# A change to a kernel

A Trainium2 kernel in Tile for eight cores. Each change is traced through the code before it is run; then its result is given, and at the end why.

## The inputs

From the reference program:

~~~python
kernel_name = 'mk_sandwich_d1_jaxref_r4_623ace'
~~~

The reference program's inputs, by name, type and shape, before any split over the cores:

~~~text
L0_attn_x: bfloat16 [2, 2048, 256]
L0_attn_ln1_g: bfloat16 [256]
L0_attn_ln1_b: bfloat16 [256]
L0_attn_ln2_g: bfloat16 [256]
L0_attn_ln2_b: bfloat16 [256]
L0_attn_time_decay: bfloat16 [256]
L0_attn_time_first: bfloat16 [256]
L0_attn_time_mix_k: bfloat16 [256]
L0_attn_time_mix_v: bfloat16 [256]
L0_attn_time_mix_r: bfloat16 [256]
L0_attn_att_Wk: bfloat16 [256, 256]
L0_attn_att_Wv: bfloat16 [256, 256]
L0_attn_att_Wr: bfloat16 [256, 256]
L0_attn_att_Wo: bfloat16 [256, 256]
L0_attn_cm_k: bfloat16 [256]
L0_attn_cm_r: bfloat16 [256]
L0_attn_ffn_Wk: bfloat16 [1024, 256]
L0_attn_ffn_Wr: bfloat16 [256, 256]
L0_attn_ffn_Wv: bfloat16 [256, 1024]
L0_ffn_ln1_g: bfloat16 [256]
L0_ffn_ln1_b: bfloat16 [256]
L0_ffn_ln2_g: bfloat16 [256]
L0_ffn_ln2_b: bfloat16 [256]
L0_ffn_Wq: bfloat16 [256, 256]
L0_ffn_Wk: bfloat16 [256, 256]
L0_ffn_Wv: bfloat16 [256, 256]
L0_ffn_Wo: bfloat16 [256, 256]
L0_ffn_Wg: bfloat16 [256, 8]
L0_ffn_W1: bfloat16 [8, 256, 1024]
L0_ffn_b1: bfloat16 [8, 1024]
L0_ffn_W2: bfloat16 [8, 1024, 256]
L0_ffn_b2: bfloat16 [8, 256]
~~~

## The kernel

This version passes the check below. Parts that the changes do not touch are left out, as marked.

~~~python
import contextlib
import math
import ml_dtypes
import numpy as np
from concourse import bass, mybir
F = mybir.dt.float32
HB = mybir.dt.bfloat16
FH = mybir.dt.float16
AF = mybir.ActivationFunctionType
ALU = mybir.AluOpType
AX = mybir.AxisListType
PSUM = bass.MemoryType.PSUM
EPS = 1e-5
GAMMA = 3.4
L_LO, L_HI = 1e-28, 1e30
NEG = -1e38
LS, LS_LN = 2.0 ** -40, -40 * math.log(2.0)
def input_shard_spec():
    return {}
def _tables():
    tab = np.zeros((8, 26), np.float32)
    for pid in range(8):
        b, r = divmod(pid, 4)
        for R in range(8):
# ... lines 25 to 32 left out
def kernel(tc, ins, outs):
    nc = tc.nc
    out = outs[0]
    A = lambda n: ins["L0_attn_" + n]
    B = lambda n: ins["L0_ffn_" + n]
    ALL = [list(range(8))]
    V, S, G, T, SY = nc.vector, nc.scalar, nc.gpsimd, nc.tensor, nc.sync
# ... lines 40 to 49 left out
    with tc.tile_pool(name="cp", bufs=1) as cp, contextlib.ExitStack() as _stk:
        astk = contextlib.ExitStack()
        ap = astk.enter_context(tc.tile_pool(name="ap", bufs=1))
        xf = A("x")[:, :, :].rearrange("b t c -> (b t) c")
        def wload(name, src, eng, rows, pool=cp):
            t = pool.tile([128, rows // 128, src.shape[1]], HB, name=name)
            eng.dma_start(out=t[:], in_=src[:, :].rearrange("(n p) c -> p n c", p=128))
            return t
        identb = cp.tile([128, 128], HB, name="identb")
        S.dma_start(out=identb[:], in_=c_eyeb[:, :])
# ... lines 60 to 63 left out
        xo = cp.tile([128, 4, 256], HB, name="xo")
        xh = cp.tile([2, 256], HB, name="xh")
        SY.dma_start(out=xo[:], in_=xf[bass.ds(pid * 512, 512), :].rearrange("(n p) c -> p n c", p=128))
        ph = (pid * 512 + 4095) & 4095
        ph2 = (pid * 512 + 4094) & 4095
        SY.dma_start(out=xh[0:1, :], in_=xf[bass.ds(ph, 1), :])
        SY.dma_start(out=xh[1:2, :], in_=xf[bass.ds(ph2, 1), :])
        tab = cp.tile([128, 26], F, name="tab")
        perm = cp.tile([2, 2], HB, name="perm")
        SY.dma_start(out=perm[:], in_=c_perm[:, :])
        SY.dma_start(out=tab[:], in_=c_tab[bass.ds(pid, 1), :].to_broadcast([128, 26]))
        prow = cp.tile([7, 256], HB, name="prow")
        prow2 = cp.tile([8, 256], HB, name="prow2")
# ... lines 77 to 84 left out
        iota = ap.tile([128, 513], F, name="iota")
        SY.dma_start(out=iota[:], in_=c_iota[:, :].to_broadcast([128, 513]))
# ... lines 87 to 90 left out
        ind8t = cp.tile([128, 8], HB, name="ind8t")
        SY.dma_start(out=ind8t[:], in_=c_ind8[:, :])
# ... lines 93 to 95 left out
        wo = wload("wo", B("Wo"), SY, 256)
        wg = wload("wg", B("Wg"), SY, 256)
        b1r = cp.tile([64, 128], HB, name="b1r")
        SY.dma_start(out=b1r[:], in_=B("b1")[:, :].rearrange("e (n f) -> (e n) f", f=128))
        b2t = cp.tile([8, 256], HB, name="b2t")
        SY.dma_start(out=b2t[:], in_=B("b2")[:, :])
        y = cp.tile([128, 4, 256], F, name="y")
        z0 = cp.tile([128, 4, 256], F, name="z0")
        hmask, hneg = tab[:, 24:25], tab[:, 25:26]
        def bn(pool, src, n, P=128, tag=""):
            mv = pool.tile([P, n, 2], F, name="mv" + tag)
            for i in range(n):
                st = pool.tile([P, 6], F, name="st" + tag, bufs=4)
                V.bn_stats(st[:], src(i))
                V.bn_aggr(mv[:, i, :], st[:])
            return mv
        def rstd(pool, mv, n, scale, bias, P=128, tag=""):
            r = pool.tile([P, n], F, name="rs" + tag)
            S.activation(r[:], mv[:, :, 1], AF.Ln, scale=scale, bias=bcol(bias)[:P, :])
            S.activation(r[:], r[:], AF.Exp, scale=-0.5)
            return r
        bc = {}
        def bcol(v):
            if v not in bc:
                t = cp.tile([128, 1], F, name="bc%d" % len(bc))
                V.memset(t[:], v)
                bc[v] = t
            return bc[v]
# ... lines 124 to 130 left out
        onesb = cp.tile([128, 128], HB, name="onesb")
        V.memset(onesb[:], 1.0)
        Kt = cp.tile([128, 8, 512], FH, name="Kt")
        Qt = cp.tile([128, 8, 512], FH, name="Qt")
        wz = ap.tile([128, 512], HB, name="wz")
        V.memset(wz[:], 0.0)
        Va = cp.tile([128, 8, 4, 2, 32], FH, name="Va")
# ... lines 138 to 142 left out
        with astk, tc.tile_pool(name="aps", bufs=1, space=PSUM) as pp:
            def tp():
                return pp.tile([128, 2, 512], FH, name="tp", bufs=2)
            def mm():
                return pp.tile([128, 512], F, name="mm", bufs=4)
            identh = cp.tile([128, 128], FH, name="identh")
# ... lines 149 to 154 left out
            def parts(mvx, sx, n, P, tag):
                nm = ap.tile([P, n], F, name="nm" + tag)
                V.scalar_tensor_tensor(nm[:], mvx[:, :, 0], -1.0, sx[:], op0=ALU.mult, op1=ALU.mult)
                res = []
                for q, src in enumerate((sx, nm)):
                    hb = ap.tile([P, n], HB, name="hb%d%s" % (q, tag))
                    lo = ap.tile([P, n], F, name="lo%d%s" % (q, tag))
                    V.tensor_copy(hb[:], src[:])
                    V.tensor_sub(lo[:], src[:], hb[:])
                    res += [src, lo]
                return res
            pk = parts(mv, s2, 4, 128, "a")
            pkh = parts(mvh, s2h, 1, 2, "h")
            dg = ap.tile([128, 4, 4, 128], HB, name="dg")
# ... lines 169 to 171 left out
            dgh = ap.tile([2, 4, 2], HB, name="dgh")
            for q in range(4):
                V.tensor_scalar(dgh[:, q, :], perm[:], pkh[q][:, 0:1], None, op0=ALU.mult)
            ptp = pp.tile([128, 2, 16], HB, name="sm", bufs=1)
            for ct in range(2):
                T.transpose(ptp[:, ct, 0:7], prow[:, ct * 128:(ct + 1) * 128], identb[:7, :7])
            pT = cp.tile([128, 2, 16], F, name="pT")
            pT2 = cp.tile([128, 2, 8], F, name="pT2")
            V.tensor_copy(pT[:, :, 0:7], ptp[:, :, 0:7])
            par = lambda i, ct: pT[:, ct, i:i + 1] if i < 7 else pT2[:, ct, i - 7:i - 6]
            wdec = cp.tile([128, 2], F, name="wdec")
# ... lines 183 to 185 left out
            uc = cp.tile([128, 2], F, name="uc")
            V.tensor_scalar(uc[:], pT[:, :, 6], C1, None, op0=ALU.add)
            zps = [mm(), mm()]
            zph = pp.tile([128, 2, 2], F, name="sm", bufs=1)
# ... lines 190 to 197 left out
            iw = ap.tile([128, 2, 513], F, name="iw")
            for ot in range(2):
                S.activation(iw[:, ot], iota[:], AF.Copy, scale=wdec[:, ot:ot + 1])
            def wT(dst_fn, src, nrow, ncol):
                for ct in range(ncol):
                    for r0 in range(0, nrow, 4):
                        n = min(4, nrow - r0)
                        t = pp.tile([128, 512], HB, name="tw", bufs=2, tag="tp")
                        for r in range(n):
                            T.transpose(t[:, r * 128:(r + 1) * 128], src[:, r0 + r, ct * 128:(ct + 1) * 128], identb[:])
                        dst_fn(ct, r0 * 128, n * 128, t)
            wT3 = ap.tile([128, 3, 2, 256], HB, name="wT3")
            for j, wr_ in enumerate((wk_r, wv_r, wr_r)):
                wT(lambda ct, o, n, t, j=j: S.copy(wT3[:, j, ct, :], t[:, :256]), wr_, 2, 2)
            xaT = ap.tile([128, 2, 514], F, name="xaT")
# ... lines 213 to 217 left out
            df = ap.tile([128, 2, 513], F, name="df")
            x32 = ap.tile([128, 2, 2, 513], F, name="x32")
            xhi = ap.tile([128, 3, 2, 513], FH, name="xhi")
            xlo = ap.tile([128, 2, 2, 513], FH, name="xlo")
# ... lines 222 to 228 left out
            kS = ap.tile([128, 2, 513], F, name="kS")
            vS = ap.tile([128, 2, 513], F, name="vS")
            er = ap.tile([128, 2, 513], F, name="er")
            psh = pp.tile([128, 6], F, name="sm", bufs=1)
# ... lines 233 to 256 left out
            wps = pp.tile([128, 512], F, name="wps", bufs=1)
            for _ in range(30):
                T.matmul(wps[:], lhsT=wz[:, 0:128], rhs=wz[:], start=True, stop=True)
            st = ap.tile([128, 3, 2, 513], F, name="st")
# ... lines 261 to 267 left out
            e1 = ap.tile([128, 2, 511], F, name="e1")
            e2 = ap.tile([128, 2, 511], F, name="e2")
            e2v = ap.tile([128, 2, 511], F, name="e2v")
# ... lines 271 to 281 left out
            sm = ap.tile([128, 3, 2], F, name="smr")
            V.tensor_copy(sm[:], st[:, :, :, 512])
            sall = ap.tile([128, 8, 3, 2], F, name="sall")
            with tc.collective(replica_groups=ALL, shared_outs=[sall[:]], sems=1) as cc:
                cc.remote_dma_broadcast_einops(sall[:].rearrange("p r s o -> p r (s o)"), sm[:].rearrange("p s o -> p (s o)"),
                                               remote_sem=cc.sems[0], repeat="R p f -> S p R f")
                cc.wait_inc(cc.sems[0], 16, acquire=[sall[:]])
            m1 = ap.tile([128, 2, 513], F, name="m1")
            E2 = ap.tile([128, 2, 513], F, name="E2")
# ... lines 291 to 302 left out
            cw = ap.tile([128, 2, 8], F, name="cw")
            for ot in range(2):
                V.scalar_tensor_tensor(cw[:, ot, :], tab[:, 0:8], wdec[:, ot:ot + 1], tab[:, 16:24], op0=ALU.mult, op1=ALU.add)
            pall = ap.tile([128, 2, 8], F, name="pall")
            V.tensor_add(pall[:], cw[:], sall[:, :, 2, :].rearrange("p r o -> p o r"))
            pm = ap.tile([128, 2], F, name="pm")
# ... lines 309 to 315 left out
            ab = ap.tile([128, 2, 2], F, name="ab")
            V.tensor_mul(pall[:], pall[:], tab[:, 8:16].unsqueeze(1).to_broadcast([128, 2, 8]))
            for s_ in range(2):
                abx = ap.tile([128, 2, 8], F, name="abx", bufs=2)
                V.tensor_mul(abx[:], pall[:], sall[:, :, s_, :].rearrange("p r o -> p o r"))
                V.reduce_sum(ab[:, s_, :], abx[:], axis=AX.X)
            rw = ap.tile([128, 2, 513], FH, name="rw")
# ... lines 323 to 329 left out
            ptp2 = pp.tile([128, 2, 8], HB, name="sm", bufs=1)
# ... lines 331 to 334 left out
            b1p = pp.tile([128, 64], HB, name="tw", bufs=2, tag="tp")
            T.transpose(b1p[:], b1r[:], identb[:64, :64])
            b1T = cp.tile([128, 64], F, name="b1T")
            V.tensor_copy(b1T[:], b1p[:])
            woT = ap.tile([128, 2, 256], HB, name="woT")
            wT(lambda ct, o, n, t: S.copy(woT[:, ct, o:o + n], t[:, :n]), wo_r, 2, 2)
            fkT = ap.tile([128, 2, 1024], HB, name="fkT")
            wT(lambda ct, o, n, t: S.mul(fkT[:, ct, o:o + n], t[:, :n], 0.0625), fk_r, 8, 2)
            frT = ap.tile([128, 2, 256], HB, name="frT")
            wT(lambda ct, o, n, t: S.copy(frT[:, ct, o:o + n], t[:, :n]), fr_r, 2, 2)
            fvT = ap.tile([128, 8, 256], HB, name="fvT")
            c256 = ap.tile([128, 1], F, name="c256")
# ... lines 347 to 349 left out
            x0h = ap.tile([2, 256], F, name="x0h")
            nm1 = ap.tile([128, 4], F, name="nm1")
            nm1h = ap.tile([2, 1], F, name="nm1h")
# ... lines 353 to 356 left out
            x0b = ap.tile([128, 2, 4, 256], FH, name="x0b")
# ... lines 358 to 361 left out
            x1h = ap.tile([1, 256], F, name="x1h")
# ... lines 363 to 378 left out
            nm2 = ap.tile([128, 4], F, name="nm2")
            V.scalar_tensor_tensor(nm2[:], mv2[:, :, 0], -1.0, t2[:], op0=ALU.mult, op1=ALU.mult)
            z2 = ap.tile([128, 4, 256], FH, name="zz")
            z2h = ap.tile([1, 256], FH, name="z2h")
# ... lines 383 to 390 left out
            xcT = ap.tile([128, 2, 513], FH, name="xcT")
            zt = tp()
            zth = pp.tile([128, 2, 2], FH, name="sm", bufs=1)
# ... lines 394 to 404 left out
            df2 = ap.tile([128, 2, 512], FH, name="df2")
            xk2 = ap.tile([128, 2, 512], FH, name="xk2")
            xr2 = ap.tile([128, 2, 512], FH, name="xr2")
# ... lines 408 to 414 left out
            kk = ap.tile([128, 8, 512], FH, name="kk")
            for h in range(8):
# ... lines 417 to 419 left out
                rl = ap.tile([128, 512], F, name="rl", bufs=3)
# ... lines 421 to 425 left out
            sg = ap.tile([128, 4, 256], F, name="sg")
# ... lines 427 to 441 left out
            def rsm(mvx, i, scale, bias, tag):
                r = ap.tile([128, 2, 2], F, name="rm" + tag, bufs=2)
                S.activation(r[:, 0], mvx[:, i:i + 2, 1], AF.Ln, scale=scale, bias=bcol(bias)[:, :])
                S.activation(r[:, 0], r[:, 0], AF.Exp, scale=-0.5)
                V.scalar_tensor_tensor(r[:, 1], mvx[:, i:i + 2, 0], -1.0, r[:, 0], op0=ALU.mult, op1=ALU.mult)
                return r
            z4 = ap.tile([128, 4, 256], FH, name="zz")
            mv3 = ap.tile([128, 4, 2], F, name="mv3")
            mv4 = ap.tile([128, 4, 2], F, name="mv4")
            for i in range(0, 4, 2):
                for k in (i, i + 1):
                    bst = ap.tile([128, 6], F, name="bst", bufs=4)
# ... lines 454 to 456 left out
                for k in (i, i + 1):
                    S.activation(x2[:, k, :], x2[:, k, :], AF.Identity, scale=r[:, 0, k - i:k - i + 1], bias=r[:, 1, k - i:k - i + 1])
                    V.tensor_add(y[:, k, :], x2[:, k, :], xo[:, k, :])
                    bst = ap.tile([128, 6], F, name="bst", bufs=4)
# ... lines 461 to 468 left out
            wkg = ap.tile([128, 2, 256], FH, name="wkg")
# ... lines 470 to 475 left out
            zT = ap.tile([128, 2, 512], FH, name="zT")
            hT = ap.tile([128, 2, 512], FH, name="hT")
# ... lines 478 to 480 left out
            ks = ap.tile([128, 2, 512], FH, name="ks")
            qs = ap.tile([128, 2, 512], FH, name="qs")
            sqk = ap.tile([128, 2, 512], HB, name="sqk")
            sqq = ap.tile([128, 2, 512], HB, name="sqq")
            vs = ap.tile([128, 8, 4, 32], FH, name="vs")
            sak = ap.tile([128, 2], F, name="sak")
            sakb = ap.tile([128, 2], HB, name="sakb")
# ... lines 488 to 499 left out
            for i in range(4):
# ... lines 501 to 503 left out
                src = ps[:, :256].rearrange("p (h s d) -> p s h d", h=2, s=8)
                V.tensor_copy(vs[:, :, i, :].rearrange("p s (h d) -> p s h d", h=2), src)
            nk = ap.tile([8, 2], F, name="nk")
            cs = ap.tile([8, 2, 512], F, name="cs")
            csh = ap.tile([8, 2, 512], FH, name="csh")
            V.tensor_copy(sakb[:], sak[:])
            psn = pp.tile([128, 2], F, name="sm", bufs=1)
            T.matmul(psn[0:8, :], lhsT=ind8t[:], rhs=sakb[:], start=True, stop=True)
            V.tensor_scalar(nk[:], psn[0:8, :], GAMMA * GAMMA / (512.0 * 16.0), None, op0=ALU.mult)
            for hl in range(2):
                ps = mm()
                T.matmul(ps[0:8, :], lhsT=ind8t[:], rhs=sqq[:, hl, :], start=True, stop=True)
                S.activation(cs[:, hl, :], ps[0:8, :], AF.Ln, scale=nk[:, hl:hl + 1], bias=bcol(1e-12)[0:8, :])
                S.activation(csh[:, hl, :], cs[:, hl, :], AF.Exp, scale=0.5)
            Vr = cp.tile([128, 8, 4, 32], FH, name="Vr")
            with tc.collective(replica_groups=ALL, shared_outs=[Kt[:], Qt[:], Vr[:]], sems=3) as cc:
                def send(dst, row, n, src, sem):
                    for hl in range(2):
                        for base in (0, 64):
                            o = base + 32 * hl + row
                            cc.remote_dma_broadcast_einops(dst[o:o + n], src[:, hl, :], remote_sem=cc.sems[sem],
                                                           rearrange="R (S d) t -> S d R t", sizes=dict(d=n))
                send(Kt, 0, 16, ks, 0)
                send(Qt, 0, 16, qs, 1)
                send(Qt, 16, 1, csh, 1)
                cc.remote_dma_broadcast_einops(Vr[:], vs[:], remote_sem=cc.sems[2], rearrange="R p S i c -> S p R i c")
                cc.wait_inc(cc.sems[0], 64, acquire=[Kt[:]])
                cc.wait_inc(cc.sems[1], 128, acquire=[Qt[:]])
                cc.wait_inc(cc.sems[2], 16, acquire=[Vr[:]])
        wp = _stk.enter_context(tc.tile_pool(name="wp", bufs=1))
        w1 = wp.tile([128, 8, 2, 1024], HB, name="w1")
        w2 = wp.tile([128, 8, 8, 256], HB, name="w2")
        for e in range(8):
            G.dma_start(out=w1[:, e], in_=B("W1")[e, :, :].rearrange("(n p) f -> p n f", p=128))
            G.dma_start(out=w2[:, e], in_=B("W2")[e, :, :].rearrange("(n p) d -> p n d", p=128))
        V.tensor_copy(Va[:, :, :, :, 0:16], Vr[:].rearrange("p r i (h d) -> p r i h d", h=2))
        onesh = wp.tile([128, 1], FH, name="onesh")
        V.memset(onesh[:], 1.0)
        of = out[:, :, :].rearrange("b t c -> (b t) c")
        def attend(bp, good):
            pools = []
            def ms(dt=F):
                return pools[-1].tile([128, 512], dt, name="ms" if dt == F else "mh", bufs=2 if len(pools) == 1 else 8, tag="ms")
            def warm():
                if len(pools) == 1:
                    T.matmul(ms()[:], lhsT=w1[:, 0, 0, 0:128], rhs=w1[:, 0, 0, 0:512], start=True, stop=True)
            def post(rd, acc):
                last = rd == 3
                ac = bp.tile([64, 8, 128], F, name="ac", bufs=2)
                for b in range(2):
                    V.tensor_copy(ac[:, 4 * b:4 * b + 4, :], acc[64 * b:64 * b + 64, :].rearrange("p (r t) -> p r t", r=4))
                cl = bp.tile([128, 2, 2, 128], F, name="cl", bufs=2)
                with tc.collective(replica_groups=ALL, shared_outs=[cl[:]], sems=1) as cc:
                    for s_ in range(2):
                        for hl in range(2):
                            o = 32 * hl + 16 * s_
                            cc.remote_dma_broadcast_einops(cl[:, s_, hl, :], ac[o:o + 16], remote_sem=cc.sems[0],
                                                           rearrange="R d S t -> S (R d) t")
                    cc.wait_inc(cc.sems[0], 64, acquire=[cl[:]])
                yield 2
                rc = bp.tile([128, 2, 128], F, name="rc", bufs=2)
                V.tensor_scalar(rc[:], cl[:, 1], L_LO, None, op0=ALU.max)
                V.reciprocal(rc[:], rc[:])
                cn = bp.tile([128, 2, 128], FH, name="cn", bufs=2)
                V.tensor_mul(cn[:], cl[:, 0], rc[:])
                yield 3
                xb = bp.tile([128, 256], F, name="xb", bufs=2)
                ps = ms()
                for hl in range(2):
                    T.matmul(ps[:, :256], lhsT=cn[:, hl, :], rhs=wo[:, hl, :], start=hl == 0, stop=hl == 1)
                V.tensor_add(xb[:], ps[:, :256], z0[:, rd, :])
                mv = bn(bp, lambda i: xb[:], 1, tag="e")
                warm()
                yield 1
                t6 = rstd(bp, mv, 1, 1.0, EPS, tag="e")
                z5 = bp.tile([128, 256], FH, name="z5", bufs=2)
                V.tensor_scalar(z5[:], xb[:], mv[:, 0, 0:1], t6[:], op0=ALU.subtract, op1=ALU.mult)
                warm()
                yield 1
                warm()
                yield 1
                zt = ms(FH)
                xt = bp.tile([128, 2, 128], FH, name="xt", bufs=2)
                for ct in range(2):
                    T.transpose(zt[:, ct * 128:(ct + 1) * 128], z5[:, ct * 128:(ct + 1) * 128], identh[:])
                for ct in range(2):
                    V.tensor_scalar(xt[:, ct, :], zt[:, ct * 128:(ct + 1) * 128], par(13, ct), par(14, ct), op0=ALU.mult, op1=ALU.add)
                warm()
                yield 1
                lg = ms()
                for ct in range(2):
                    T.matmul(lg[:, 0:8], lhsT=xt[:, ct, :], rhs=wg[:, ct, :], start=ct == 0, stop=ct == 1)
                lgs = bp.tile([128, 8], F, name="lgs", bufs=2)
                srt = bp.tile([128, 8], F, name="srt", bufs=2)
                wt = bp.tile([128, 8], F, name="wt", bufs=2)
                ws = bp.tile([128, 1], F, name="ws", bufs=2)
                V.tensor_copy(lgs[:], lg[:, 0:8])
                V.max(srt[:], lgs[:])
                V.tensor_scalar(wt[:], lgs[:], srt[:, 0:1], None, op0=ALU.subtract)
                hp = bp.tile([128, 64, 128], FH, name="hp", bufs=2)
                h1 = bp.tile([128, 64, 128], FH, name="h1", bufs=1)
                for f4 in range(16):
                    ps = ms()[:].rearrange("p (k t) -> p k t", k=4)
                    for k in range(4):
                        e, f = divmod(4 * f4 + k, 8)
                        for ct in range(2):
                            T.matmul(ps[:, k, :], lhsT=w1[:, e, ct, f * 128:(f + 1) * 128], rhs=xt[:, ct, :], start=ct == 0, stop=ct == 1)
                    V.tensor_add(hp[:, 4 * f4:4 * f4 + 4, :], ps, b1T[:, 4 * f4:4 * f4 + 4].unsqueeze(2).to_broadcast([128, 4, 128]))
                    if f4 == 1:
                        S.activation(wt[:], wt[:], AF.Exp)
                        V.scalar_tensor_tensor(wt[:], lgs[:], srt[:, 1:2], wt[:], op0=ALU.is_ge, op1=ALU.mult, accum_out=ws[:])
                        V.reciprocal(ws[:], ws[:])
                        V.tensor_scalar(wt[:], wt[:], ws[:], None, op0=ALU.mult)
                        wth = bp.tile([128, 8], FH, name="wth", bufs=2)
                        V.tensor_copy(wth[:], wt[:])
                        if good is not None:
                            gd = bp.tile([128, 2, 128], F, name="gd", bufs=2)
                            V.tensor_scalar(gd[:], cl[:, 1], L_LO, None, op0=ALU.is_ge)
                            V.scalar_tensor_tensor(gd[:], cl[:, 1], L_HI, gd[:], op0=ALU.is_le, op1=ALU.mult, accum_out=good[:, rd:rd + 1])
                    if f4 == 5:
                        wtT = ms(FH)
                        T.transpose(wtT[0:8, 0:128], wth[:], identh[:])
                        wts = bp.tile([8, 128], FH, name="wts", bufs=2)
                        V.tensor_copy(wts[:], wtT[0:8, 0:128])
                    if f4 == 8:
                        yp = ms()
                        T.matmul(yp[:, :256], lhsT=wts[:], rhs=b2t[:], start=True, stop=True)
                        V.tensor_add(xb[:], yp[:, :256], xb[:])
                    if f4 == 9 and last and good is not None:
                        with tc.collective(replica_groups=ALL, shared_outs=[goods[:]], sems=1) as cc:
                            cc.remote_dma_broadcast_einops(goods[:].rearrange("p r s -> p r s"), good[:], remote_sem=cc.sems[0], repeat="R p f -> S p R f")
                            cc.wait_inc(cc.sems[0], 16, acquire=[goods[:]])
                        gh = bp.tile([128, 32], FH, name="gh")
                        V.tensor_copy(gh[:], goods[:].rearrange("p r s -> p (r s)"))
                    yield 1
                if last and good is not None:
                    gp = ms()
                    T.matmul(gp[0:1, 0:32], lhsT=onesh[:], rhs=gh[:], start=True, stop=True)
                    gs = bp.tile([1, 1], F, name="gs")
                    V.reduce_sum(gs[:], gp[0:1, 0:32], axis=AX.X)
                    V.tensor_scalar(flag[:], gs[:], 8 * 128 * 1024.0, None, op0=ALU.not_equal)
                order = [0, 1, 2, 3, 4, 5, 6, 7] if last else [6, 7, 0, 1, 2, 3, 4, 5]
                step = 1 if last else 2
                for o in range(0, 8, step):
                    o = 8 * order[o]
                    S.activation(h1[:, o:o + 8 * step, :], hp[:, o:o + 8 * step, :], AF.Gelu_apprx_tanh)
                tc.keep_in_program_order(S.preload_act_table_set("natural_log_exp_and_others"))
                yield 1
                for e in order:
                    yp = ms()
                    for f in range(8):
                        T.matmul(yp[:, :256], lhsT=h1[:, 8 * e + f, :], rhs=w2[:, e, f, :], start=f == 0, stop=f == 7)
                    V.scalar_tensor_tensor(xb[:], yp[:, :256], wt[:, e:e + 1], xb[:], op0=ALU.mult, op1=ALU.add)
                mv = bn(bp, lambda i: xb[:], 1, tag="f")
                yield 4
                t7 = rstd(bp, mv, 1, 1.0, EPS, tag="f")
                ob = bp.tile([128, 256], HB, name="ob", bufs=2)
                V.tensor_scalar(xb[:], xb[:], mv[:, 0, 0:1], t7[:], op0=ALU.subtract, op1=ALU.mult)
                V.tensor_add(ob[:], xb[:], y[:, rd, :])
                oall = bp.tile([128, 8, 256], HB, name="oall", bufs=2)
                with tc.collective(replica_groups=ALL, shared_outs=[oall[:]], sems=1) as cc:
                    cc.remote_dma_broadcast_einops(oall[:], ob[:], remote_sem=cc.sems[0], repeat="R p f -> S p R f")
                    cc.wait_inc(cc.sems[0], 16, acquire=[oall[:]])
                o4 = of.rearrange("(r i p) c -> i p r c", r=8, p=128)
                for h in range(2):
                    SY.dma_start(out=o4[rd, :, 4 * h:4 * h + 4, :], in_=oall[:, 4 * h:4 * h + 4, :])
            units = [(rd, kt, b, hl) for rd in range(4) for kt in range(16) for b in range(2) for hl in range(2)]
            groups, o = [], 0
            while o < 256:
                groups.append(units[o:o + (2 if len(groups) % 2 else 3)])
                o += len(groups[-1])
            accs, pend, bg = {}, [], []
            def av(upto):
                while len(pend) >= 4 and pend[3][0] < upto:
                    for _, (rd, kt, b, hl), p in [pend.pop(0) for _ in range(4)]:
                        if (kt, b, hl) == (0, 0, 0):
                            accs[rd] = pp.tile([128, 512], F, name="acc", bufs=1)
                        j = 32 * (2 * b + hl)
                        T.matmul(accs[rd][j:j + 32, :], lhsT=Va[:, 4 * b + kt // 4, kt % 4, hl, :], rhs=p,
                                 start=kt == 0, stop=kt == 15)
                    if kt == 15:
                        t_ = post(rd, accs[rd])
                        bg.append([next(t_), t_])
            with tc.tile_pool(name="tps", bufs=1, space=PSUM) as pp, tc.manual_schedule(engines={mybir.EngineType.PE, mybir.EngineType.Activation}):
                pools.append(pp)
                for n, g in enumerate(groups):
                    nb = 2 if n % 2 else 3
                    sp = pp.tile([128, nb, 512], F, name="spB" if n % 2 else "spA", bufs=1)
                    for i, (rd, kt, b, hl) in enumerate(g):
                        j = 32 * (2 * b + hl)
                        T.matmul(sp[:, i, :], lhsT=Kt[j:j + 32, 4 * b + kt // 4, (kt % 4) * 128:(kt % 4 + 1) * 128],
                                 rhs=Qt[j:j + 32, 4 * b:4 * b + 4, rd * 128:(rd + 1) * 128], start=True, stop=True)
                    for t_ in list(bg):
                        t_[0] -= 1
                        if t_[0] <= 0:
                            t_[0] = next(t_[1], None)
                            if t_[0] is None:
                                bg.remove(t_)
                    pt = bp.tile([128, 3, 512], HB, name="pt", bufs=5)
                    S.activation(pt[:, :len(g), :], sp[:, :len(g), :], AF.Exp)
                    pend.extend((n, u, pt[:, i, :]) for i, u in enumerate(g))
                    av(n - 1)
                av(len(groups))
            with tc.tile_pool(name="eps", bufs=1, space=PSUM) as pp:
                pools.append(pp)
                for t_ in bg:
                    for _ in t_[1]:
                        pass
        good = wp.tile([128, 4], F, name="good")
        goods = wp.tile([128, 8, 4], F, name="goods")
        flag = wp.tile([1, 1], mybir.dt.int32, name="flag")
        with tc.tile_pool(name="tp", bufs=1) as bp:
            attend(bp, good)
        bad = nc.values_load(flag[0:1, 0:1], min_val=0, max_val=1)
        with tc.If(bad != 0):
            with tc.tile_pool(name="fb", bufs=1) as fb, tc.tile_pool(name="fbs", bufs=1, space=PSUM) as fp:
                mx = fb.tile([128, 4, 16], F, name="mx")
                for c in range(4):
                    b, j = c // 2, 32 * c
                    for qt in range(16):
                        sc = fp.tile([128, 4, 512], F, name="sc", bufs=1)
                        for kr in range(4):
                            T.matmul(sc[:, kr, :], lhsT=Qt[j:j + 16, 4 * b + qt // 4, (qt % 4) * 128:(qt % 4 + 1) * 128],
                                     rhs=Kt[j:j + 16, 4 * b + kr, :], start=True, stop=True)
                        V.reduce_max(mx[:, c, qt:qt + 1], sc[:].rearrange("p a b -> p (a b)"), axis=AX.X)
                mh = fb.tile([128, 64], FH, name="mh")
                V.tensor_copy(mh[:], mx[:].rearrange("p c q -> p (c q)"))
                mp = fp.tile([64, 128], FH, name="mp", bufs=1)
                T.transpose(mp[:], mh[:], identh[:])
                mt = fb.tile([64, 128], FH, name="mt")
                V.tensor_copy(mt[:], mp[:])
                for c in range(4):
                    SY.dma_start(out=Qt[32 * c + 16:32 * c + 17, 4 * (c // 2):4 * (c // 2) + 4, :], in_=mt[16 * c:16 * c + 16, :])
            with tc.tile_pool(name="tp2", bufs=1) as bp:
                attend(bp, None)
~~~

## The check

Each version is built for the chip and then run in the instruction-level simulator with its race detector on. The run must end, and the outputs must be finite and agree with the reference within bounds. A version can fail by a data race, a semaphore race, a deadlock, NaN or inf, wrong values, a read of memory that it has not written, or a refusal by the build. The simulator fills memory that was never written with NaN and refuses most reads of bytes that still belong to an earlier tile. Tile gives a tile its slot at its first write; tiles of one tag take their slots in the order in which the code first writes them, while other ready work may be reordered; a deadlock over slots is found when the kernel is built. The race detector takes semaphore waits and drains, with what follows from them, as order. Queue order serves between TensorE's matmuls and transposes, except in the row-tile case below; on another engine it does not order a compute instruction's write after an earlier compute instruction's read, whatever the distance. It also counts as data races, when nothing orders them, two engines on one PSUM bank and 32-partition quadrant, reads included; two matmuls from different row tiles of one tiling mode into one bank and quadrant; and two Pool instructions in which different Q7 cores both read or both write the same 16 partitions, the cores being counted from each operand's start partition. A wait on an engine's compute instruction covers its earlier compute instructions. Most reads of SBUF or PSUM bytes last written under another tensor's name are refused, padding included.

## Change 1, to the kernel above

~~~diff
--- before.py
+++ after.py
@@ -547,126 +547,201 @@
             def warm():
                 if len(pools) == 1:
                     T.matmul(ms()[:], lhsT=w1[:, 0, 0, 0:128], rhs=w1[:, 0, 0, 0:512], start=True, stop=True)
-            def post(rd, acc):
-                last = rd == 3
-                ac = bp.tile([64, 8, 128], F, name="ac", bufs=2)
-                for b in range(2):
-                    V.tensor_copy(ac[:, 4 * b:4 * b + 4, :], acc[64 * b:64 * b + 64, :].rearrange("p (r t) -> p r t", r=4))
-                cl = bp.tile([128, 2, 2, 128], F, name="cl", bufs=2)
-                with tc.collective(replica_groups=ALL, shared_outs=[cl[:]], sems=1) as cc:
-                    for s_ in range(2):
-                        for hl in range(2):
-                            o = 32 * hl + 16 * s_
-                            cc.remote_dma_broadcast_einops(cl[:, s_, hl, :], ac[o:o + 16], remote_sem=cc.sems[0],
-                                                           rearrange="R d S t -> S (R d) t")
-                    cc.wait_inc(cc.sems[0], 64, acquire=[cl[:]])
-                yield 2
-                rc = bp.tile([128, 2, 128], F, name="rc", bufs=2)
-                V.tensor_scalar(rc[:], cl[:, 1], L_LO, None, op0=ALU.max)
-                V.reciprocal(rc[:], rc[:])
-                cn = bp.tile([128, 2, 128], FH, name="cn", bufs=2)
-                V.tensor_mul(cn[:], cl[:, 0], rc[:])
-                yield 3
-                xb = bp.tile([128, 256], F, name="xb", bufs=2)
-                ps = ms()
-                for hl in range(2):
-                    T.matmul(ps[:, :256], lhsT=cn[:, hl, :], rhs=wo[:, hl, :], start=hl == 0, stop=hl == 1)
-                V.tensor_add(xb[:], ps[:, :256], z0[:, rd, :])
-                mv = bn(bp, lambda i: xb[:], 1, tag="e")
-                warm()
-                yield 1
-                t6 = rstd(bp, mv, 1, 1.0, EPS, tag="e")
-                z5 = bp.tile([128, 256], FH, name="z5", bufs=2)
-                V.tensor_scalar(z5[:], xb[:], mv[:, 0, 0:1], t6[:], op0=ALU.subtract, op1=ALU.mult)
-                warm()
-                yield 1
-                warm()
-                yield 1
-                zt = ms(FH)
-                xt = bp.tile([128, 2, 128], FH, name="xt", bufs=2)
-                for ct in range(2):
-                    T.transpose(zt[:, ct * 128:(ct + 1) * 128], z5[:, ct * 128:(ct + 1) * 128], identh[:])
-                for ct in range(2):
-                    V.tensor_scalar(xt[:, ct, :], zt[:, ct * 128:(ct + 1) * 128], par(13, ct), par(14, ct), op0=ALU.mult, op1=ALU.add)
-                warm()
-                yield 1
-                lg = ms()
-                for ct in range(2):
-                    T.matmul(lg[:, 0:8], lhsT=xt[:, ct, :], rhs=wg[:, ct, :], start=ct == 0, stop=ct == 1)
-                lgs = bp.tile([128, 8], F, name="lgs", bufs=2)
-                srt = bp.tile([128, 8], F, name="srt", bufs=2)
-                wt = bp.tile([128, 8], F, name="wt", bufs=2)
-                ws = bp.tile([128, 1], F, name="ws", bufs=2)
-                V.tensor_copy(lgs[:], lg[:, 0:8])
-                V.max(srt[:], lgs[:])
-                V.tensor_scalar(wt[:], lgs[:], srt[:, 0:1], None, op0=ALU.subtract)
-                hp = bp.tile([128, 64, 128], FH, name="hp", bufs=2)
-                h1 = bp.tile([128, 64, 128], FH, name="h1", bufs=1)
-                for f4 in range(16):
+            def rsq(mv, tag):
+                v = bp.tile([128, 3], F, name="rv" + tag, bufs=2)
+                iy = bp.tile([128, 1], mybir.dt.int32, name="ri" + tag, bufs=2)
+                V.tensor_scalar(v[:, 0:1], mv[:, 0, 1:2], EPS, None, op0=ALU.add)
+                V.tensor_scalar(iy[:], v[:, 0:1].bitcast(mybir.dt.int32), 1, None, op0=ALU.logical_shift_right)
+                V.tensor_scalar(iy[:], iy[:], -1.0, float(0x5F3759DF), op0=ALU.mult, op1=ALU.add)
+                V.tensor_scalar(v[:, 1:2], v[:, 0:1], -0.5, None, op0=ALU.mult)
+                r = bp.tile([128, 1], F, name="rr" + tag, bufs=2)
+                src = iy[:].bitcast(F)
+                for _ in range(3):
+                    V.scalar_tensor_tensor(v[:, 2:3], src, v[:, 1:2], src, op0=ALU.mult, op1=ALU.mult)
+                    V.scalar_tensor_tensor(r[:], v[:, 2:3], 1.5, src, op0=ALU.add, op1=ALU.mult)
+                    src = r[:]
+                return r
+            class Q:
+                def __init__(q, rd, acc):
+                    q.rd, q.last = rd, rd == 3
+                    ac = bp.tile([64, 8, 128], F, name="ac", bufs=2)
+                    for b in range(2):
+                        src = acc[64 * b:64 * b + 64, :].rearrange("p (r t) -> p r t", r=4)
+                        if q.last and b:
+                            S.copy(ac[:, 4 * b:4 * b + 4, :], src)
+                        else:
+                            V.tensor_copy(ac[:, 4 * b:4 * b + 4, :], src)
+                    q.cl = cl = bp.tile([128, 2, 2, 128], F, name="cl", bufs=2)
+                    with tc.collective(replica_groups=ALL, shared_outs=[cl[:]], sems=1) as cc:
+                        for s_ in range(2):
+                            for hl in range(2):
+                                o = 32 * hl + 16 * s_
+                                cc.remote_dma_broadcast_einops(cl[:, s_, hl, :], ac[o:o + 16], remote_sem=cc.sems[0],
+                                                               rearrange="R d S t -> S (R d) t")
+                        cc.wait_inc(cc.sems[0], 64, acquire=[cl[:]])
+                def norm(q):
+                    rc = bp.tile([128, 2, 128], F, name="rc", bufs=2)
+                    V.tensor_scalar(rc[:], q.cl[:, 1], L_LO, None, op0=ALU.max)
+                    V.reciprocal(rc[:], rc[:])
+                    q.cn = bp.tile([128, 2, 128], FH, name="cn", bufs=2)
+                    V.tensor_mul(q.cn[:], q.cl[:, 0], rc[:])
+                def proj(q):
+                    q.xb = bp.tile([128, 256], F, name="xb", bufs=2)
+                    ps = ms()
+                    for hl in range(2):
+                        T.matmul(ps[:, :256], lhsT=q.cn[:, hl, :], rhs=wo[:, hl, :], start=hl == 0, stop=hl == 1)
+                    V.tensor_add(q.xb[:], ps[:, :256], z0[:, q.rd, :])
+                    mv = bn(bp, lambda i: q.xb[:], 1, tag="e")
+                    t6 = rsq(mv, "e")
+                    q.z5 = bp.tile([128, 256], FH, name="z5", bufs=2)
+                    V.tensor_scalar(q.z5[:], q.xb[:], mv[:, 0, 0:1], t6[:], op0=ALU.subtract, op1=ALU.mult)
+                def tr(q):
+                    zt = ms(FH)
+                    q.xt = bp.tile([128, 2, 128], FH, name="xt", bufs=2)
+                    for ct in range(2):
+                        T.transpose(zt[:, ct * 128:(ct + 1) * 128], q.z5[:, ct * 128:(ct + 1) * 128], identh[:])
+                    for ct in range(2):
+                        V.tensor_scalar(q.xt[:, ct, :], zt[:, ct * 128:(ct + 1) * 128], par(13, ct), par(14, ct), op0=ALU.mult, op1=ALU.add)
+                    q.hp = bp.tile([128, 64, 128], FH, name="hp", bufs=2)
+                    q.h1 = bp.tile([128, 64, 128], FH, name="h1", bufs=1)
+                def route(q):
+                    lg = ms()
+                    for ct in range(2):
+                        T.matmul(lg[:, 0:8], lhsT=q.xt[:, ct, :], rhs=wg[:, ct, :], start=ct == 0, stop=ct == 1)
+                    q.lgs = bp.tile([128, 8], F, name="lgs", bufs=2)
+                    q.srt = bp.tile([128, 8], F, name="srt", bufs=2)
+                    q.wt = bp.tile([128, 8], F, name="wt", bufs=2)
+                    hs = bp.tile([128, 1], F, name="hs", bufs=2)
+                    V.tensor_copy(q.lgs[:], lg[:, 0:8])
+                    V.max(q.srt[:], q.lgs[:])
+                    V.tensor_add(hs[:], q.srt[:, 0:1], q.srt[:, 1:2])
+                    V.tensor_scalar(hs[:], hs[:], 0.5, None, op0=ALU.mult)
+                    V.tensor_scalar(q.wt[:], q.lgs[:], hs[:], None, op0=ALU.subtract)
+                def weights(q):
+                    S.activation(q.wt[:], q.wt[:], AF.Tanh)
+                    V.tensor_scalar(q.wt[:], q.wt[:], 0.5, 0.5, op0=ALU.mult, op1=ALU.add)
+                    V.scalar_tensor_tensor(q.wt[:], q.lgs[:], q.srt[:, 1:2], q.wt[:], op0=ALU.is_ge, op1=ALU.mult)
+                    q.wth = bp.tile([128, 8], FH, name="wth", bufs=2)
+                    V.tensor_copy(q.wth[:], q.wt[:])
+                    if good is not None:
+                        gd = bp.tile([128, 2, 128], F, name="gd", bufs=2)
+                        V.tensor_scalar(gd[:], q.cl[:, 1], L_LO, None, op0=ALU.is_ge)
+                        V.scalar_tensor_tensor(gd[:], q.cl[:, 1], L_HI, gd[:], op0=ALU.is_le, op1=ALU.mult, accum_out=good[:, q.rd:q.rd + 1])
+                def up(q, f4, direct=False):
                     ps = ms()[:].rearrange("p (k t) -> p k t", k=4)
                     for k in range(4):
                         e, f = divmod(4 * f4 + k, 8)
                         for ct in range(2):
-                            T.matmul(ps[:, k, :], lhsT=w1[:, e, ct, f * 128:(f + 1) * 128], rhs=xt[:, ct, :], start=ct == 0, stop=ct == 1)
-                    V.tensor_add(hp[:, 4 * f4:4 * f4 + 4, :], ps, b1T[:, 4 * f4:4 * f4 + 4].unsqueeze(2).to_broadcast([128, 4, 128]))
+                            T.matmul(ps[:, k, :], lhsT=w1[:, e, ct, f * 128:(f + 1) * 128], rhs=q.xt[:, ct, :], start=ct == 0, stop=ct == 1)
+                    if direct:
+                        for k in range(4):
+                            c = 4 * f4 + k
+                            S.activation(q.h1[:, c, :], ps[:, k, :], AF.Gelu_apprx_tanh, bias=b1T[:, c:c + 1])
+                    else:
+                        V.tensor_add(q.hp[:, 4 * f4:4 * f4 + 4, :], ps, b1T[:, 4 * f4:4 * f4 + 4].unsqueeze(2).to_broadcast([128, 4, 128]))
                     if f4 == 1:
-                        S.activation(wt[:], wt[:], AF.Exp)
-                        V.scalar_tensor_tensor(wt[:], lgs[:], srt[:, 1:2], wt[:], op0=ALU.is_ge, op1=ALU.mult, accum_out=ws[:])
-                        V.reciprocal(ws[:], ws[:])
-                        V.tensor_scalar(wt[:], wt[:], ws[:], None, op0=ALU.mult)
-                        wth = bp.tile([128, 8], FH, name="wth", bufs=2)
-                        V.tensor_copy(wth[:], wt[:])
-                        if good is not None:
-                            gd = bp.tile([128, 2, 128], F, name="gd", bufs=2)
-                            V.tensor_scalar(gd[:], cl[:, 1], L_LO, None, op0=ALU.is_ge)
-                            V.scalar_tensor_tensor(gd[:], cl[:, 1], L_HI, gd[:], op0=ALU.is_le, op1=ALU.mult, accum_out=good[:, rd:rd + 1])
+                        q.weights()
                     if f4 == 5:
                         wtT = ms(FH)
-                        T.transpose(wtT[0:8, 0:128], wth[:], identh[:])
-                        wts = bp.tile([8, 128], FH, name="wts", bufs=2)
-                        V.tensor_copy(wts[:], wtT[0:8, 0:128])
+                        T.transpose(wtT[0:8, 0:128], q.wth[:], identh[:])
+                        q.wts = bp.tile([8, 128], FH, name="wts", bufs=2)
+                        V.tensor_copy(q.wts[:], wtT[0:8, 0:128])
                     if f4 == 8:
                         yp = ms()
-                        T.matmul(yp[:, :256], lhsT=wts[:], rhs=b2t[:], start=True, stop=True)
-                        V.tensor_add(xb[:], yp[:, :256], xb[:])
-                    if f4 == 9 and last and good is not None:
-                        with tc.collective(replica_groups=ALL, shared_outs=[goods[:]], sems=1) as cc:
-                            cc.remote_dma_broadcast_einops(goods[:].rearrange("p r s -> p r s"), good[:], remote_sem=cc.sems[0], repeat="R p f -> S p R f")
-                            cc.wait_inc(cc.sems[0], 16, acquire=[goods[:]])
-                        gh = bp.tile([128, 32], FH, name="gh")
-                        V.tensor_copy(gh[:], goods[:].rearrange("p r s -> p (r s)"))
+                        T.matmul(yp[:, :256], lhsT=q.wts[:], rhs=b2t[:], start=True, stop=True)
+                        V.tensor_add(q.xb[:], yp[:, :256], q.xb[:])
+                def gelu(q, o, n):
+                    S.activation(q.h1[:, o:o + n, :], q.hp[:, o:o + n, :], AF.Gelu_apprx_tanh)
+                def down(q, e):
+                    yp = ms()
+                    for f in range(8):
+                        T.matmul(yp[:, :256], lhsT=q.h1[:, 8 * e + f, :], rhs=w2[:, e, f, :], start=f == 0, stop=f == 7)
+                    V.scalar_tensor_tensor(q.xb[:], yp[:, :256], q.wt[:, e:e + 1], q.xb[:], op0=ALU.mult, op1=ALU.add)
+                def fin(q):
+                    mv = bn(bp, lambda i: q.xb[:], 1, tag="f")
+                    t7 = rsq(mv, "f")
+                    ob = bp.tile([128, 256], HB, name="ob", bufs=2)
+                    V.tensor_scalar(q.xb[:], q.xb[:], mv[:, 0, 0:1], t7[:], op0=ALU.subtract, op1=ALU.mult)
+                    V.tensor_add(ob[:], q.xb[:], y[:, q.rd, :])
+                    oall = bp.tile([128, 8, 256], HB, name="oall", bufs=2)
+                    with tc.collective(replica_groups=ALL, shared_outs=[oall[:]], sems=1) as cc:
+                        cc.remote_dma_broadcast_einops(oall[:], ob[:], remote_sem=cc.sems[0], repeat="R p f -> S p R f")
+                        cc.wait_inc(cc.sems[0], 16, acquire=[oall[:]])
+                    o4 = of.rearrange("(r i p) c -> i p r c", r=8, p=128)
+                    for h in range(2):
+                        SY.dma_start(out=o4[q.rd, :, 4 * h:4 * h + 4, :], in_=oall[:, 4 * h:4 * h + 4, :])
+            qs_ = {}
+            def post(rd, acc):
+                q = qs_[rd] = Q(rd, acc)
+                if q.last:
+                    return
+                yield 2
+                q.norm()
+                yield 3
+                q.proj()
+                for _ in range(3):
+                    warm()
                     yield 1
-                if last and good is not None:
-                    gp = ms()
-                    T.matmul(gp[0:1, 0:32], lhsT=onesh[:], rhs=gh[:], start=True, stop=True)
-                    gs = bp.tile([1, 1], F, name="gs")
-                    V.reduce_sum(gs[:], gp[0:1, 0:32], axis=AX.X)
-                    V.tensor_scalar(flag[:], gs[:], 8 * 128 * 1024.0, None, op0=ALU.not_equal)
-                order = [0, 1, 2, 3, 4, 5, 6, 7] if last else [6, 7, 0, 1, 2, 3, 4, 5]
-                step = 1 if last else 2
-                for o in range(0, 8, step):
-                    o = 8 * order[o]
-                    S.activation(h1[:, o:o + 8 * step, :], hp[:, o:o + 8 * step, :], AF.Gelu_apprx_tanh)
-                tc.keep_in_program_order(S.preload_act_table_set("natural_log_exp_and_others"))
+                q.tr()
+                warm()
+                yield 1
+                q.route()
+                for f4 in range(16):
+                    q.up(f4)
+                    yield 1
+                if rd == 2:
+                    return
+                order = [6, 7, 0, 1, 2, 3, 4, 5]
+                for o in order[::2]:
+                    q.gelu(8 * o, 16)
+                tc.keep_in_program_order(S.preload_act_table_set("exp_and_others"))
                 yield 1
                 for e in order:
-                    yp = ms()
-                    for f in range(8):
-                        T.matmul(yp[:, :256], lhsT=h1[:, 8 * e + f, :], rhs=w2[:, e, f, :], start=f == 0, stop=f == 7)
-                    V.scalar_tensor_tensor(xb[:], yp[:, :256], wt[:, e:e + 1], xb[:], op0=ALU.mult, op1=ALU.add)
-                mv = bn(bp, lambda i: xb[:], 1, tag="f")
-                yield 4
-                t7 = rstd(bp, mv, 1, 1.0, EPS, tag="f")
-                ob = bp.tile([128, 256], HB, name="ob", bufs=2)
-                V.tensor_scalar(xb[:], xb[:], mv[:, 0, 0:1], t7[:], op0=ALU.subtract, op1=ALU.mult)
-                V.tensor_add(ob[:], xb[:], y[:, rd, :])
-                oall = bp.tile([128, 8, 256], HB, name="oall", bufs=2)
-                with tc.collective(replica_groups=ALL, shared_outs=[oall[:]], sems=1) as cc:
-                    cc.remote_dma_broadcast_einops(oall[:], ob[:], remote_sem=cc.sems[0], repeat="R p f -> S p R f")
-                    cc.wait_inc(cc.sems[0], 16, acquire=[oall[:]])
-                o4 = of.rearrange("(r i p) c -> i p r c", r=8, p=128)
-                for h in range(2):
-                    SY.dma_start(out=o4[rd, :, 4 * h:4 * h + 4, :], in_=oall[:, 4 * h:4 * h + 4, :])
+                    q.down(e)
+                q.fin()
+            def tail():
+                q, p = qs_[2], qs_[3]
+                order = [6, 7, 0, 1, 2, 3, 4, 5]
+                for o in order[::2]:
+                    q.gelu(8 * o, 16)
+                p.norm()
+                q.down(6)
+                q.down(7)
+                p.proj()
+                q.down(0)
+                q.down(1)
+                p.tr()
+                p.route()
+                dn = [(q, 2), (q, 3), (q, 4), (q, 5)] + [(p, e) for e in range(8)]
+                for f4 in range(16):
+                    direct = f4 % 3 == 2
+                    p.up(f4, direct)
+                    if not direct:
+                        p.gelu(4 * f4, 4)
+                    if f4 % 2 and f4 < 8:
+                        o_, e = dn.pop(0)
+                        o_.down(e)
+                    elif f4 % 2:
+                        if f4 == 9:
+                            q.fin()
+                            if good is not None:
+                                with tc.collective(replica_groups=ALL, shared_outs=[goods[:]], sems=1) as cc:
+                                    cc.remote_dma_broadcast_einops(goods[:].rearrange("p r s -> p r s"), good[:], remote_sem=cc.sems[0], repeat="R p f -> S p R f")
+                                    cc.wait_inc(cc.sems[0], 16, acquire=[goods[:]])
+                                gh = bp.tile([128, 32], FH, name="gh")
+                                V.tensor_copy(gh[:], goods[:].rearrange("p r s -> p (r s)"))
+                        o_, e = dn.pop(0)
+                        o_.down(e)
+                while dn:
+                    if len(dn) == 2 and good is not None:
+                        gp = ms()
+                        T.matmul(gp[0:1, 0:32], lhsT=onesh[:], rhs=gh[:], start=True, stop=True)
+                        gs = bp.tile([1, 1], F, name="gs")
+                        V.reduce_sum(gs[:], gp[0:1, 0:32], axis=AX.X)
+                        V.tensor_scalar(flag[:], gs[:], 8 * 128 * 1024.0, None, op0=ALU.not_equal)
+                    o_, e = dn.pop(0)
+                    o_.down(e)
+                p.fin()
             units = [(rd, kt, b, hl) for rd in range(4) for kt in range(16) for b in range(2) for hl in range(2)]
             groups, o = [], 0
             while o < 256:
@@ -683,9 +758,11 @@
                                  start=kt == 0, stop=kt == 15)
                     if kt == 15:
                         t_ = post(rd, accs[rd])
-                        bg.append([next(t_), t_])
-            with tc.tile_pool(name="tps", bufs=1, space=PSUM) as pp, tc.manual_schedule(engines={mybir.EngineType.PE, mybir.EngineType.Activation}):
+                        bg.append([next(t_, None), t_])
+            with tc.manual_schedule(engines={mybir.EngineType.PE, mybir.EngineType.Activation}), contextlib.ExitStack() as pstk:
+                pp = pstk.enter_context(tc.tile_pool(name="tps", bufs=1, space=PSUM))
                 pools.append(pp)
+                tc.keep_in_program_order(S.preload_act_table_set("exp_and_others"))
                 for n, g in enumerate(groups):
                     nb = 2 if n % 2 else 3
                     sp = pp.tile([128, nb, 512], F, name="spB" if n % 2 else "spA", bufs=1)
@@ -704,11 +781,12 @@
                     pend.extend((n, u, pt[:, i, :]) for i, u in enumerate(g))
                     av(n - 1)
                 av(len(groups))
-            with tc.tile_pool(name="eps", bufs=1, space=PSUM) as pp:
-                pools.append(pp)
                 for t_ in bg:
                     for _ in t_[1]:
                         pass
+                pstk.close()
+                pools.append(pstk.enter_context(tc.tile_pool(name="eps", bufs=1, space=PSUM)))
+                tail()
         good = wp.tile([128, 4], F, name="good")
         goods = wp.tile([128, 8, 4], F, name="goods")
         flag = wp.tile([1, 1], mybir.dt.int32, name="flag")
~~~

### Trace

1. Hunks in order.
 (a) `rsq` replaces `rstd` for tags e and f: int32 tile `ri`, scratch `rv` [128,3], result `rr`, all on Vector.
 (b) `post` is split into class `Q`. The rd 3 half-copy of `acc` moves to Scalar, routing uses Tanh, and `up` gains `direct`, which writes `h1` straight from PSUM. `hp` stays at bufs=2 and `h1` at bufs=1.
 (c) New `post` returns early for rd 3 (before any yield) and rd 2 (after 16 `up`s). Preloads become "exp_and_others".
 (d) `tail()` interleaves q (rd 2) with p (rd 3).
 (e) `next(t_, None)`; `manual_schedule` for PE and Activation now also covers the drain, pool `eps` and `tail()`.

2. `rsq` values. Does the integer trick survive the fp32 ALU? The shift is a bit operation, and the Trainium skill's page on DVE scalar operands says that mode passes raw bits. The next line, `op0=ALU.mult, op1=ALU.add` with -1.0 and 0x5F3759DF, is arithmetic in fp32 on numbers near 2^30, so it rounds by some tens of units. That is a relative change of about 1e-5 in the seed. Three passes of `v2 = src*(-0.5x)*src; r = (v2+1.5)*src` remove it. Every column of `rv` is written before it is read: column 0 by the EPS add, column 1 by the -0.5 product, column 2 inside the loop. The seed is harmless.

3. Routing values. With two experts kept, the old weights were 1/(1+e^d) and e^d/(1+e^d). The new ones are 0.5+0.5*tanh(l - mean of the top two). For the top expert, l minus the mean is (l1-l2)/2, and 0.5+0.5*tanh(x/2) is the sigmoid of x, so the pair sums to 1. The `is_ge srt[:, 1:2]` mask clears the others. The values agree.

4. Generator counts. rd 3 gives `[None, t_]`; can `t_[0] -= 1` meet None? Groups alternate 3 and 2 units, so 256 units make 103 groups. The last unit lies in group 102, and the call `av(n - 1)` at n=102 takes only groups below 101. rd 3 is therefore appended by `av(len(groups))`, after the loop. The drain iterates an exhausted generator for it. rd 2 ends near group 77 and has about 25 counts to spend; it is removed in the loop or exhausted by the drain. Either way `qs_[2]` has all its `up`s before `tail()`.

5. PSUM. In `tps`: spA 3 banks, spB 2, `acc` 1, `ms` 2, together 8. `eps` opens after `pstk.close()` and has `ms` with 8 slots, since `len(pools)` is 2. The rd 3 evacuation has Vector on partitions 0-63 and Scalar on 64-127 of the `acc` bank, which are different quadrants; the PSUM page allows that.

6. Tag `h1`, bufs=1. Which tiles share the slot? `tr` makes `q.h1` for each round, all under one tag with one slot of 64*128*2 = 16 KiB per partition. In `tail()`, `q.h1` is first written by `q.gelu(48, 16)` and the three further gelus. Its readers are the eight `q.down(e)`: 6, 7, 0 and 1 come before the f4 loop; 2, 3, 4 and 5 come from `dn`, at f4 = 1, 3, 5 and 7. The slot is free for `p.h1` only when the PE has finished `q.down(5)` at f4=7.

7. First write of `p.h1`. At f4=0, `direct` is False (0 % 3 = 0), so `p.gelu(0, 4)` issues `S.activation(q.h1[:, o:o + n, :], ...)` on rd 3's tile. It must wait for step 6's release. The question is whether the PE can get to `q.down(5)` without anything from Activation behind that gelu.

8. Run of the two queues in written order, which is what `manual_schedule(engines={PE, Activation})` evidently asks for.
 f4=0: PE does up(0), Vector writes `hp`; Activation stands at p.gelu(0,4).
 f4=1: PE does up(1); `weights` puts `S.activation(q.wt[:], q.wt[:], AF.Tanh)` on Activation behind that gelu, then p.gelu(4,4). PE does q.down(2), whose inputs are ready.
 f4=2: direct; PE writes one `ms` slot, and its four gelus queue behind.
 f4=3: up(3), q.down(3).
 f4=4: up(4).
 f4=5: up(5) is direct, then inside `up` comes `T.transpose(wtT[0:8, 0:128], q.wth[:], identh[:])`. `q.wth` is p's, written by `V.tensor_copy(q.wth[:], q.wt[:])` after the Tanh. Only after this transpose comes q.down(4), and q.down(5) follows at f4=7.

9. Closing the chain. The transpose waits for `wth`; `wth` for the Tanh; the Tanh stands behind p.gelu(0,4) on Activation; that gelu waits for the `h1` slot; the slot waits for q.down(4) and q.down(5); both stand behind the transpose on the PE. This is a cycle. Do the eight `ms` slots matter? Up to f4=5, Activation is the pending reader of only the f4=2 and f4=5 tiles, so these slots are not the first obstacle. Can Vector break it by reordering? No link depends on Vector's order: its copy needs Tanh data. Would different rows of `h1` allow an early start? The slot passes as a whole tile, and p.gelu(0,4) writes chunks 0-3 of the same bytes.

10. Comparison with the earlier rounds. For rd 0 and 1, Tanh and the transpose occur in `up` before that round's own gelus, and `q.down` of the same round follows them; the next round's gelu comes after those. The old rd 3 code likewise put its gelus after f4=15, with rd 2's downs already issued. Only the new interleave places a p.gelu ahead of p's Tanh while q's downs remain.

11. Rest of the change. `goods` is broadcast at f4=9, after `good[:, 3]` is written by `weights` at f4=1, and `gh` is read when two entries of `dn` remain, after it is written. `b1T` as bias is [128,1] per chunk in fp32, a legal per-partition operand for an Activation reading PSUM. No second fault appears there.

12. Weighing. The slot cycle in step 9 depends only on written order on the two manually scheduled engines, not on timing; the one assumption is that manual scheduling keeps that order. Numeric changes close, and bank use closes. The forecast is that the build finds a wait cycle over the single `h1` slot between Activation and the PE.

Verdict before the run: it deadlocks (chance of passing: 8 in 100).

### Result

The version deadlocked.

~~~text
concourse.bass_interp.DeadlockException: Deadlock detected!
Tile h1_2942 (needed by I-2965, InstActivation from kernel.py::654) is waiting for a slot of tag 'h1' (without tag= or offset=, a tile's tag is its name) of pool 'tp' (bufs=1); all of that tag's slots are held by h1_2521.
If the tiles on a line above must be live at the same time, raise bufs= for their tag or give some of them another tag.
Core 0, ins I-2976, InstActivation from kernel.py::621 deadlocked waiting for instruction I-2965, InstActivation from kernel.py::654 to start in instruction I-2976
Core 0, ins I-2977, InstTensorScalarPtr from kernel.py::622 deadlocked waiting for instruction I-2976, InstActivation from kernel.py::621 to complete in instruction I-2977
Core 0, ins I-2978, InstTensorScalarPtr from kernel.py::623 deadlocked waiting for instruction I-2977, InstTensorScalarPtr from kernel.py::622 to complete in instruction I-2978
Core 0, ins I-2980, InstTensorCopy from kernel.py::625 deadlocked waiting for instruction I-2978, InstTensorScalarPtr from kernel.py::623 to complete in instruction I-2980
Core 0, ins I-2984, InstActivation from kernel.py::654 deadlocked waiting for instruction I-2976, InstActivation from kernel.py::621 to start in instruction I-2984
Core 0, ins I-3004, InstActivation from kernel.py::639 deadlocked waiting for instruction I-2984, InstActivation from kernel.py::654 to start in instruction I-3004
Core 0, ins I-3005, InstActivation from kernel.py::639 deadlocked waiting for instruction I-3004, InstActivation from kernel.py::639 to start in instruction I-3005
Core 0, ins I-3006, InstActivation from kernel.py::639 deadlocked waiting for instruction I-3004, InstActivation from kernel.py::639 to start in instruction I-3006
Core 0, ins I-3007, InstActivation from kernels/tile_own_a63e99d44ae
~~~

## Trying a fix

Step 9 found it: I-2965 is p.gelu(0, 4), waiting for the `h1` slot held by h1_2521; Tanh I-2976 and copy I-2980 wait behind it. The message is cut before the PE. With the single `h1` slot the first p gelu can run only after q.down(5); reordering spares another 16 KiB `h1` slot.

~~~diff
--- before.py
+++ after.py
@@ -715,11 +715,14 @@
                 dn = [(q, 2), (q, 3), (q, 4), (q, 5)] + [(p, e) for e in range(8)]
                 for f4 in range(16):
-                    direct = f4 % 3 == 2
+                    direct = f4 > 7 and f4 % 3 == 2
                     p.up(f4, direct)
-                    if not direct:
+                    if f4 > 7 and not direct:
                         p.gelu(4 * f4, 4)
                     if f4 % 2 and f4 < 8:
                         o_, e = dn.pop(0)
                         o_.down(e)
+                        if f4 == 7:
+                            p.gelu(0, 16)
+                            p.gelu(16, 16)
                     elif f4 % 2:
                         if f4 == 9:
~~~

Every PE instruction up to q.down(5) now needs only the q gelus and the Tanh from Activation, so the slot is released. The ups 0 to 7 fill `hp` chunks 0-31, which the two deferred gelus cover; direct rounds 8, 11 and 14 and the others cover 32-63 before their downs. No space is added. The remaining risk is a fault that the deadlock hid, in `rsq`, the Scalar copy or the late pool `eps`. Chance of passing: 80 in 100.

The patched version passed the check.

The run confirms that the deferred gelus break the cycle and that no fault hid behind it in the check; the patched version was not run on a chip. The patch cures the fault. It gives up p's gelus beside q's last four downs, and the direct rounds 2 and 5. "needs only the q gelus and the Tanh from Activation" is false: `p.proj` also depends on the `S.copy` into `ac`.

## Why change 1 failed

The rule that decides the case comes from the check's terms and the message: a tile waits at its first write for a slot of its tag, and a manually scheduled engine keeps its written order. In the earlier kernel a round's gelus followed all sixteen of its up-steps, and by then the previous round's downs were already written.

On a chip. The build stops while the instructions are being ordered, so no program exists and nothing reaches a chip.

The trace in hindsight. The forecast was right. Steps 6 to 9 decided it, and they hold. The recount agrees: 103 groups, `dn` popped at f4=1, 3, 5 and 7 for experts 2 to 5, and 16 KiB per partition for an `h1` tile.

Step 12 rested on the assumption that manual scheduling keeps written order. The message bears that out for Activation, where the Tanh waits for the gelu "to start". The PE order is not printed there, but the patched version changes only where p's gelus stand and how two rounds reach `h1`, and it passes. The trace named no second fault. The patched version keeps `rsq`, the Tanh routing and the bank use, so those closures hold in the simulator's check.

To carry over. When rounds are interleaved on engines kept in written order, check each tag that has fewer slots than the tiles the rounds hold at once, here `h1` with `bufs=1`: find the first write that needs a slot still held, and see whether any remaining use of the tile that holds it waits on anything queued behind that write.
